# A change to a kernel

A Trainium2 kernel in raw Bass. Each change is traced through the code before it is run; then its result is given, and at the end why.

## The inputs

From the reference program:

~~~python
kernel_name = 'mk_early_fusion_d2_tok_img1024_r4_2afa81'
~~~

The reference program's inputs, by name, type and shape:

~~~text
x: float32 [8, 256, 256, 1]
txt: float32 [8, 32, 256]
L0_tok_Wa: float32 [1024, 1]
L0_tok_ba: float32 [1]
L0_tok_Wd1: float32 [3072, 3]
L0_tok_bd1: float32 [3]
L0_tok_Wd2: float32 [12288, 3]
L0_tok_bd2: float32 [3]
L0_tok_Wd3: float32 [49152, 3]
L0_tok_bd3: float32 [3]
L0_attn_Wq: float32 [256, 256]
L0_attn_bq: float32 [256]
L0_attn_Wk: float32 [256, 256]
L0_attn_bk: float32 [256]
L0_attn_Wv: float32 [256, 256]
L0_attn_bv: float32 [256]
L0_ffn_router_weight: float32 [8, 256]
L0_ffn_correction_bias: float32 [8]
L0_ffn_w_gate: float32 [8, 256, 128]
L0_ffn_w_up: float32 [8, 256, 128]
L0_ffn_w_down: float32 [8, 128, 256]
L0_ffn_sw_gate: float32 [256, 128]
L0_ffn_sw_up: float32 [256, 128]
L0_ffn_sw_down: float32 [128, 256]
L1_attn_Wq: float32 [256, 256]
L1_attn_bq: float32 [256]
L1_attn_Wk: float32 [64, 256]
L1_attn_bk: float32 [64]
L1_attn_Wv: float32 [64, 256]
L1_attn_bv: float32 [64]
L1_attn_Wo: float32 [256, 256]
L1_attn_bo: float32 [256]
L1_ffn_gate_w: float32 [8, 256]
L1_ffn_lb_bias: float32 [8]
L1_ffn_expert_gate_w: float32 [8, 128, 256]
L1_ffn_expert_up_w: float32 [8, 128, 256]
L1_ffn_expert_down_w: float32 [8, 256, 128]
L1_ffn_shared_gate_w: float32 [256, 256]
L1_ffn_shared_up_w: float32 [256, 256]
L1_ffn_shared_down_w: float32 [256, 256]
~~~

## The kernel

This version passes the check below. Parts that the changes do not touch are left out, as marked.

~~~python
from contextlib import ExitStack
import concourse.bass as bass
from concourse import mybir
ALU = mybir.AluOpType
ACT = mybir.ActivationFunctionType
AX_X = mybir.AxisListType.X
F32 = mybir.dt.float32
F32R = mybir.dt.float32r
ds = bass.ds
P = 128
IMGS = 8
RG = P // IMGS
SIDE = 256
D = 256
KC = D // P
ROWS = SIDE // RG
TXT_T = 2
NT = ROWS + TXT_T
TOK = NT * P
POS = TOK // IMGS
GT = 3
# ... lines 22 to 27 stand in the diff
NGQ, HPG, HD = 4, 4, 16
HQ = HPG * POS
KT = 96
NKT = POS // KT
# ... lines 32 to 38 stand in the diff
NSH = NS // 2
NAV = NGQ * NKT
NCK = (3 * (RG * SIDE // 2 // 2 + RG * SIDE // 4 // 4 + RG * SIDE // 8 // 8) + RG * SIDE // 8 // 8) // P
WT_C = NCK * 3 * RG + RG + RG
WCOLS = {0: (9 * KC * P, 9 * KC * P, 9 * D), 1: (10 * KC * P, 10 * KC * P, 10 * D)}
def wait(eng, sem, value):
    if isinstance(value, int) and value <= 0:
        return
    eng.wait_ge(sem, value)
class Own:
    def __init__(self, eng, sem):
        self.eng, self.sem, self.n, self.base = eng, sem, 0, 0
# ... lines 51 to 53 left out
    def settle(self):
        self.eng.wait_ge(self.sem, self.base + self.n)
# ... lines 56 to 62 left out
def build(nc, A, out):
# ... lines 64 to 90 left out
    mv = keep("mv", [P, NT, 2])
    mt = keep("mt", [P, 4, NT])
    rstd = keep("rstd", [P, NT])
    nmr = keep("nmr", [P, NT])
    minus_half = keep("minus_half", [P, 1])
    bqk0 = keep("bqk0", [P, 4])
    bv0 = keep("bv0", [P, D])
    bq1 = keep("bq1", [P, 3])
    bo1 = keep("bo1", [P, D])
# ... lines 100 to 162 left out
    for L in range(2):
# ... lines 164 to 188 left out
    QS = [seq(f"QS{p}", [P, NGQ // 2 * HQ], F32R, cur=k1) for p in range(NQB)]
    KS = [seq(f"KS{p}", [P, NGQ // 2 * POS], F32R, cur=k1) for p in range(NQB)]
    PR = seq("PR", [P, (NRA + NRB) * 3, CW], cur=k1)
    VA = [seq(f"VA{p}", [P, NKT, NGQ, 32], cur=k1) for p in range(2)]
    qf = [seq(f"qf{p}", [P, 3, POS], cur=k1) for p in range(2)]
    qh = seq("qh", [P, 3, POS], F32R, cur=k1)
# ... lines 195 to 205 left out
    yT = seq("yT", [P, NGQ // 2, TOK], cur=k1)
# ... lines 207 to 211 left out
    xnp = at("xnp", [P, 2, GT, D], F32, ak[0])
    a1h = seq("a1h", [P, KC, 3 * P], F32R, cur=ak)
    a1l = seq("a1l", [P, KC, 3 * P], F32R, cur=ak)
    wo = seq("wo", [P, NGQ // 2, D], cur=ak)
    assert 6 * D * 4 <= 2 * KC * 3 * P * 4
    PS = ctx.enter_context(nc.psum_tensor("PS", [P, 8, 512], F32))
    scrH = nc.dram_tensor("scrH", (IMGS, P, 3, POS), F32, kind="Internal").ap()
    scrL = nc.dram_tensor("scrL", (IMGS, P, 3, POS), F32, kind="Internal").ap()
# ... lines 220 to 227 left out
    names = """d_x0 d_x1 t_det t_T t_ev t_acc d_txt d_const d_wd d_bias d_qkv d_small d_w0 d_w1 d_a1 d_wo d_out
        dve_own act_own pool_own var_ready std_ready rstd_ready
        dots_ready dots_sum wex_in wex_ready wts_ready dsc_ready img_done
        const_pool qkv_hi qkv_split rw_split0 rw_split1
        b_xn b_T b_hi b_x b_qk b_dqk b_aqk b_qs b_hb b_v b_vev b_d2 b_dm b_exp b_pt b_ptev b_av b_res
# ... lines 233 to 239 stand in the diff
    for c in "cep":
        for n in ("xn", "T", "hi", "lo"):
            sem(f"{c}_{n}")
    for L in range(2):
        for n in ("lg", "lgT", "lgt", "st", "sig", "lraw", "tot", "sum", "cmb", "gu", "silu", "mul", "ah", "al", "dn", "acc"):
            sem(f"f{L}_{n}")
    assert len(S) < 200, len(S)
    s = S
    block = ctx.enter_context(nc.Block())
    def group_ps(bank):
# ... lines 250 to 255 stand in the diff
            sp.dma_start(x_in[:, n * 8:n * 8 + 8, :], A["x"][:, n * 8:n * 8 + 8, :]).then_inc(s[f"d_x{n}"], 16)
        for n, t in enumerate((ident, same_img, far_mask)):
            sp.dma_start(t[:, :], A["consts"][:, n, :]).then_inc(s["d_const"], 16)
        sp.dma_start(wT[:, :], A["wT"]).then_inc(s["d_wd"], 16)
        sp.dma_start(h[:, ROWS:NT, :], A["txt"]).then_inc(s["d_txt"], 16)
        sp.dma_start(spread[:, :, :], A["spread"]).then_inc(s["d_const"], 16)
        sp.dma_start(halves[:, :], A["halves"]).then_inc(s["d_const"], 16)
        sp.dma_start(lbias[:, :], A["lbias"].broadcast_to([P, 10])).then_inc(s["d_bias"], 16)
        sp.dma_start(qkv_raw[:, :, :, :], A["qkv0"]).then_inc(s["d_qkv"], 16)
        sp.dma_start(bqk0[:, :], A["bqk0"]).then_inc(s["d_small"], 16)
        sp.dma_start(bv0[:, :], A["bv0"].broadcast_to([P, D])).then_inc(s["d_small"], 16)
        sp.dma_start(bq1[:, :], A["bq1"]).then_inc(s["d_small"], 16)
        sp.dma_start(bo1[:, :], A["bo1"].broadcast_to([P, D])).then_inc(s["d_small"], 16)
        sp.dma_start(cb0[:, :], A["cb0"].broadcast_to([P, NE])).then_inc(s["d_small"], 16)
        sp.dma_start(lb1[:, :], A["lb1"].broadcast_to([P, NE])).then_inc(s["d_small"], 16)
        for L in range(2):
            sp.dma_start(rw[L][:, :, :], A[f"rw{L}"]).then_inc(s["d_small"], 16)
        sp.dma_start(a1raw[:, :, :], A["a1"]).then_inc(s["d_a1"], 16)
        sp.dma_start(wo[:, :, :], A["wo1"]).then_inc(s["d_wo"], 16)
        sp.wait_ge(s["dots_ready"], 1)
        sp.dma_start(W_raw[0][:, :], A["w0"]).then_inc(s["d_w0"], 16)
        def minus_ones(p):
            for a in range(2):
                r = TILE * a + MROW
                sp.dma_start(KS[p][r:r + 2, :].bitcast(F32), neg1[:, :]).then_inc(s["d_wo"], 16)
        def stack_out(i):
# ... lines 282 to 322 stand in the diff
        with sp.Fori(0, NG) as g:
            sp.wait_ge(s["f1_acc"], 10 * (g + 1))
            sp.dma_start(out[:, ds(g * GT, GT), :], h[:, ds(g * GT, GT), :]).then_inc(s["d_out"], 16)
        sp.wait_ge(s["d_out"], 16 * NG)
    @block.gpsimd
    def _(pool):
        own = Own(pool, s["pool_own"])
        nc.gpsimd.memset(ones[:, :], 1.0).then_inc(s["const_pool"], 1)
# ... lines 331 to 339 stand in the diff
        pool.wait_ge(s["d_small"], 16 * 8)
        pool.wait_ge(s["qkv_hi"], 2)
        for L in range(2):
            nc.gpsimd.tensor_tensor(rwl[L][:, :, :], rw[L][:, :, :], rwh[L][:, :, :].bitcast(F32), ALU.subtract).then_inc(s["rw_split0"], 1)
        n0 = sum(WCOLS[0]) // NG
        def l0(i):
            pool.wait_ge(s["b_aqk"], 2 * i + 1)
            wait(pool, s["b_d2"], i)
            nc.gpsimd.tensor_tensor(qs[:, :], qsq[:, 0], qsq[:, 1], ALU.add)
            pool.wait_ge(s["b_aqk"], 2 * i + 2)
            nc.gpsimd.tensor_tensor(ks[:, :], ksq[:, 0], ksq[:, 1], ALU.add).then_inc(s["b_qs"], 1)
            pool.wait_ge(s["b_xn"], i + 1)
            for t in range(GT):
                nc.gpsimd.tensor_tensor(h[:, ds(i * GT + t, 1), :].squeeze(1), h[:, ds(i * GT + t, 1), :].squeeze(1), bv0[:, :], ALU.add).then_inc(s["b_hb"], 1)
            pool.wait_ge(s["w_hi0"], i + 1)
            nc.gpsimd.tensor_tensor(W_l[0][:, ds(i * n0, n0)], W_raw[0][:, ds(i * n0, n0)], W_h[0][:, ds(i * n0, n0)].bitcast(F32), ALU.subtract).then_inc(s["w_split0"], 1)
# ... lines 356 to 361 left out
        nc.gpsimd.memset(neg1[:, :], -1.0).then_inc(s["e_const"], 1)
        nc.gpsimd.memset(MX[:, :, :], 0.0).then_inc(s["e_const"], 1)
        def low_halves(i):
            for m in range(3):
                pool.wait_ge(s["e_hi3"], 3 * i + m + 1)
                if m == 0:
                    wait(pool, s["e_out"], 32 * i)
                nc.gpsimd.tensor_tensor(ql[:, m], qf[i % 2][:, m], qh[:, m].bitcast(F32), ALU.subtract).then_inc(s["e_split"], 1)
        low_halves(0)
        for p in range(2):
            own(nc.gpsimd.memset(VA[p][:, :, :, :], 0.0))
        own.settle()
        for p in range(2):
            own(nc.gpsimd.memset(VA[p][0:KT, :, 0::2, HD:HD + 1], 1.0))
            own(nc.gpsimd.memset(VA[p][0:KT, :, 1::2, 0:1], 1.0))
        own(nc.gpsimd.memset(recb[:, :, :], 0.0))
# ... lines 378 to 390 stand in the diff
            pool.wait_ge(s["e_y"], i + 1)
            for q in range(NGQ // 2):
                nc.gpsimd.tensor_tensor(img(yT[:, q, :], i), recb[:, 2 * q, :].rearrange("p (j c) -> p j c", j=NT),
                                        recb[:, 2 * q + 1, :].rearrange("p (j c) -> p j c", j=NT), ALU.add).then_inc(s["e_yt"], 1)
        for it in range(1, IMGS + 3):
            if live(it, -1):
# ... lines 397 to 408 stand in the diff
    @block.scalar
    def _(act):
        A_ = nc.scalar.activation
        for j in range(NCK // 4):
            act.wait_ge(s["t_T"], j + 1)
            A_(detT[:, j * 4 * P:(j + 1) * 4 * P], PS[:, j % 6, :], ACT.Copy).then_inc(s["t_ev"], 1)
        act.wait_ge(s["d_qkv"], 16)
        A_(qkv_h[:, :, :, :], qkv_raw[:, :, :, :], ACT.Copy).then_inc(s["qkv_hi"], 1)
        act.wait_ge(s["d_small"], 16 * 8)
        A_(rwh[0][:, :, :], rw[0][:, :, :], ACT.Copy)
        A_(rwh[1][:, :, :], rw[1][:, :, :], ACT.Copy).then_inc(s["qkv_hi"], 1)
        act.wait_ge(s["wex_in"], 1)
        A_(wex[:, 0:9], wex[:, 0:9], ACT.Exp)
        A_(wex[:, 9:10], lg[:, 9:10], ACT.Exp, scale=-1.0).then_inc(s["wex_ready"], 1)
        act.wait_ge(s["wts_ready"], 1)
        for n in (2, 1, 0):
            c = 3 * (2 - n) + 2
            A_(dsc[n][:, :, :], det[n][:, 2], ACT.Copy, scale=wts[:, c:c + 1]).then_inc(s["dsc_ready"], 1)
        roots = [0]
        def std(a, n):
            roots[0] += 1
            act.wait_ge(s["var_ready"], roots[0])
            A_(rstd[:, a:a + n], mt[:, 0, a:a + n], ACT.Sqrt).then_inc(s["std_ready"], 1)
        std(0, GT)
        n0 = sum(WCOLS[0]) // NG
        def ln_hi(i):
            act.wait_ge(s["b_T"], i + 1)
            wait(act, s["b_v"], i)
            A_(xwh[:, :, :].rearrange("p k (t c) -> p t k c", t=GT), group_ps(2).rearrange("p t (k c) -> p t k c", k=KC), ACT.Copy).then_inc(s["b_hi"], 1)
        def l0(i, prev, cur, nxt):
            if cur:
                wait(act, s["b_qs"], i)
                act.wait_ge(s["b_dqk"], 2 * i + 1)
                A_(qsq[:, :, :], qT[:, :, :], ACT.Square).then_inc(s["b_aqk"], 1)
            if prev:
                act.wait_ge(s["b_pt"], i)
                wait(act, s["b_av"], i - 1)
                A_(PT[:, :, :], PS[:, 7, 0:GW].rearrange("p (t c) -> p t c", t=GT), ACT.Copy).then_inc(s["b_ptev"], 1)
            if cur:
                act.wait_ge(s["b_dqk"], 2 * i + 2)
                A_(ksq[:, :, :], km2[:, :, :], ACT.Square, scale=0.5).then_inc(s["b_aqk"], 1)
                act.wait_ge(s["b_v"], i + 1)
                wait(act, s["b_av"], i)
                A_(v_sb[:, :, :], group_ps(4), ACT.Copy).then_inc(s["b_vev"], 1)
            if nxt:
                ln_hi(i + 1)
            if cur:
                if isinstance(i, int) and i == 0:
                    act.wait_ge(s["d_w0"], 16)
                A_(W_h[0][:, ds(i * n0, n0)], W_raw[0][:, ds(i * n0, n0)], ACT.Copy).then_inc(s["w_hi0"], 1)
# ... lines 459 to 472 left out
        def high(c, g, bank):
            act.wait_ge(s[f"{c}_T"], g + 1)
            A_(xTh[:, :, ds(g * GW, GW)].rearrange("p k (t c) -> p t k c", t=GT), group_ps(bank).rearrange("p t (k c) -> p t k c", k=KC), ACT.Copy).then_inc(s[f"{c}_hi"], 1)
        def logits(L, g, b, bank):
            act.wait_ge(s[f"f{L}_lg"], g + 1)
            A_(lgT[:, b], PS[0:NE, bank, 0:GW], ACT.Copy).then_inc(s[f"f{L}_lgT"], 1)
        def prep(c, off, L=None):
# ... lines 480 to 487 left out
        def sigmoid(L, bank):
            if L == 0:
                act.wait_ge(s["f0_lgt"], NG)
                A_(sc[:, :, :], PS[:, bank, 0:NT * NE].rearrange("p (j e) -> p j e", e=NE), ACT.Sigmoid).then_inc(s["f0_sig"], 1)
            else:
                act.wait_ge(s["f1_lraw"], 1)
                A_(sc[:, :, :], sc[:, :, :], ACT.Sigmoid).then_inc(s["f1_sig"], 1)
        def experts(L, gu):
            ne = 9 + L
            def body(r):
                for k in range(gu * ne):
# ... lines 499 to 501 left out
                    A_(sg[:, b], PS[:, b, 0:GW], ACT.Silu).then_inc(s[f"f{L}_silu"], 1)
                    act.wait_ge(s[f"f{L}_mul"], n + 1)
                    wait(act, s[f"f{L}_dn"], n - 1)
                    A_(ah[:, b], aa[:, b], ACT.Copy).then_inc(s[f"f{L}_ah"], 1)
            turns = NG // gu
            body(0)
            with act.Fori(1, turns) as r:
                body(r)
        act.wait_ge(s["d_a1"], 16)
        A_(a1h[:, :, :], a1raw[:, :, :], ACT.Copy).then_inc(s["e_a1h"], 1)
        prep("c", 2, 0)
        sigmoid(0, 7)
        experts(0, 2)
        std(0, REST)
        prep("e", 0)
# ... lines 517 to 528 stand in the diff
                        ring_free(G, NRA, 0)
                        ring_free(G, NRB, 1)
# ... lines 531 to 543 stand in the diff
                    act.wait_ge(s["e_vt"], i + 1)
                    wait(act, s["e_avt"], (i - 1) * NAV)
                    for kt in range(NKT):
# ... lines 547 to 555 stand in the diff
                        b = SUM_U.index(U)
                        act.wait_ge(s["e_yr"], NGQ * (i + 1))
                        r = 0 if b else HD
                        act.dma_start(scrS[i, :, b::2], yr[i % 3][r:P:32, b::2, :]).then_inc(s["e_so"], 16)
                    if U == SM_U:
                        act.wait_ge(s["e_so"], 32 * (i + 1))
                        wait(act, s["e_rec"], i)
                        act.dma_start(sm[:, :], scrS[i].rearrange("h g q -> (h g q)").rearrange("(p c) -> p c", c=SW)).then_inc(s["e_sums"], 16)
                    if U == RO_U:
                        act.wait_ge(s["e_rec"], i + 1)
                        act.dma_start(scrR[i].rearrange("h g q -> (h g q)").rearrange("(p c) -> p c", c=SW), rec[:, :]).then_inc(s["e_ro"], 16)
                if live(it, 4) and not last_image(it - 4) and U in RB_U and it < IMGS + 2:
                    inverses_in(it - 4, RB_U.index(U))
            if it == IMGS + 1:
                for n in range(len(RB_U)):
                    inverses_in(IMGS - 2, n)
        def inverses_in(i, n):
            hh, b = divmod(n, 2)
            if n == 0:
                act.wait_ge(s["e_ro"], 16 * (i + 1))
                wait(act, s["e_yt"], NGQ // 2 * i)
            r = 32 * hh + HD * b
            act.dma_start(recb[r:r + HD, b::2, :], scrR[i, hh, b::2].unsqueeze(0).broadcast_to([HD, NGQ // 2, POS])).then_inc(s["e_rb"], 16)
        def y_raw(i, n):
# ... lines 580 to 604 stand in the diff
    def _(dve):
        V = nc.vector
        own = Own(dve, s["dve_own"])
        roots = [0]
        def moments(a, n):
            z = slice(a, a + n)
            me, mo = stats[:, z, 1], stats[:, z, 4]
            own(V.tensor_tensor(mt[:, 0, z], me, mo, ALU.add))
            own(V.tensor_tensor(mt[:, 1, z], me, mo, ALU.subtract))
            own(V.tensor_tensor(mt[:, 2, z], stats[:, z, 2], stats[:, z, 5], ALU.add))
            own.settle()
            own(V.tensor_scalar(mv[:, z, 0], mt[:, 0, z], 0.5, None, ALU.mult))
            own(V.scalar_tensor_tensor(out=mt[:, 3, z], in0=mt[:, 1, z], scalar=0.25, in1=mt[:, 1, z], op0=ALU.mult, op1=ALU.mult))
            own.settle()
            own(V.scalar_tensor_tensor(out=mv[:, z, 1], in0=mt[:, 2, z], scalar=1.0 / D, in1=mt[:, 3, z], op0=ALU.mult, op1=ALU.add))
            own.settle()
            V.tensor_scalar(mt[:, 0, z], mv[:, z, 1], LN_EPS, None, ALU.add).then_inc(s["var_ready"], 1)
# ... lines 622 to 626 left out
        src = x_in[:, :, :]
        for n in range(NLV):
# ... lines 629 to 639 left out
            V.tensor_tensor(det[n][:, 1], hv[:, :, 0, :], hv[:, :, 1, :], ALU.add).then_inc(s["t_det"], 1)
            V.tensor_tensor(det[n][:, 2], hv[:, :, 0, :], hv[:, :, 1, :], ALU.subtract).then_inc(s["t_det"], 1)
            if n == NLV - 1:
                V.tensor_tensor(app[n], lv[:, :, 0, :], lv[:, :, 1, :], ALU.add).then_inc(s["t_det"], 1)
            else:
                own(V.tensor_tensor(app[n], lv[:, :, 0, :], lv[:, :, 1, :], ALU.add))
                own.settle()
                src = app[n]
# ... lines 648 to 652 left out
        V.tensor_reduce(lg[:, :], dmul[:, :, :], AX_X, ALU.add).then_inc(s["dots_ready"], 1)
# ... lines 654 to 662 left out
        V.tensor_tensor(e3, l3, wmx[:, :].unsqueeze(2).broadcast_to([P, 3, 3]), ALU.subtract).then_inc(s["wex_in"], 1)
# ... lines 664 to 694 left out
        def bn(j, tile):
            return V.bn_stats(stats[:, ds(j, 1), :].squeeze(1), tile)
# ... lines 697 to 770 left out
        def xn_(c, g, buf):
            for t in range(GT):
                ins = normalise(buf[:, t], g * GT + t)
            ins.then_inc(s[f"{c}_xn"], 1)
        def low(c, g, bank):
            dve.wait_ge(s[f"{c}_hi"], g + 1)
            V.tensor_tensor(xTl[:, :, ds(g * GW, GW)].rearrange("p k (t c) -> p t k c", t=GT), group_ps(bank).rearrange("p t (k c) -> p t k c", k=KC),
                            xTh[:, :, ds(g * GW, GW)].rearrange("p k (t c) -> p t k c", t=GT).bitcast(F32), ALU.subtract).then_inc(s[f"{c}_lo"], 1)
# ... lines 779 to 858 left out
        def experts(L, gu, before_last=None):
            ne = 9 + L
            per = gu * ne
            def gated(n, k):
# ... lines 863 to 865 left out
                V.tensor_tensor(aa[:, b], sg[:, b], PS[:, 2 + b, 0:GW], ALU.mult).then_inc(s[f"f{L}_mul"], 1)
            def low(n, k):
                b = k % 2
                dve.wait_ge(s[f"f{L}_ah"], n + 1)
                wait(dve, s[f"f{L}_dn"], n - 1)
                V.tensor_tensor(al[:, b], aa[:, b], ah[:, b].bitcast(F32), ALU.subtract).then_inc(s[f"f{L}_al"], 1)
            def tile_stats(n, g, t):
                dve.wait_ge(s["f0_acc"], n + 1 - t)
                bn(g * GT + t, h[:, ds(g * GT + t, 1), :].squeeze(1)).then_inc(s["f0_st"], 1)
# ... lines 875 to 914 left out
        moments(REST, GT)
        prep("c", xnc, 2)
        def before_last():
            dve.wait_ge(s["f0_st"], REST)
            moments(0, REST)
            ahead("e", xn1)
        experts(0, 2, before_last)
        for t in range(GT):
            own(bn(REST + t, h[:, REST + t, :]))
# ... lines 924 to 929 stand in the diff
                if live(it, k):
                    i, hf = it - k, c // (NSH // 2)
                    dve.wait_ge(s["e_s"], NSH * i + c + 1)
                    if i == 0 and c == 0:
                        dve.wait_ge(s["e_const"], 2)
                    if c % (NSH // 2) == 0:
# ... lines 936 to 948 stand in the diff
                    wait(dve, s["e_mout"], 32 * (2 * i + b - 1))
                    own(V.tensor_copy(Mh[:, b], PS[0:NSH, 7, 0:P]))
                    own.settle()
                    V.tensor_tensor(Ml[:, b], PS[0:NSH, 7, 0:P], Mh[:, b].bitcast(F32), ALU.subtract).then_inc(s["e_msplit"], 1)
                if U == REC_U and live(it, 3) and not last_image(it - 3):
                    i = it - 3
                    dve.wait_ge(s["e_sums"], 16 * (i + 1))
                    wait(dve, s["e_ro"], 16 * i)
                    V.reciprocal(rec[:, :], sm[:, :]).then_inc(s["e_rec"], 1)
                for n in last_at(it, U):
                    g = Y_G[n]
                    b = (qf[0][:, 0], qf[0][:, 1], qf[0][:, 2], qf[1][:, 0])[g]
                    if n == 0:
                        dve.wait_ge(s["e_split"], 3 * IMGS)
                    dve.wait_ge(s["e_sb"], n + 1)
                    own(V.reciprocal(b, PS[:, 7, 0:POS]))
                    own.settle()
                    dve.wait_ge(s["e_yr"], NGQ * (IMGS - 1) + n + 1)
                    V.scalar_tensor_tensor(out=b, in0=yr[(IMGS - 1) % 3][:, g], scalar=halves[:, g % 2:g % 2 + 1], in1=b, op0=ALU.mult, op1=ALU.mult)\
                        .then_inc(s["e_yl"], 1)
                    if g % 2:
                        a = (qf[0][:, 0], qf[0][:, 2])[g // 2]
# ... lines 971 to 995 stand in the diff
    def _(pe):
        M = nc.tensor.matmul
        def split3(out_, pairs, start=True, stop=True):
            n = len(pairs)
            for c, (wh, wl, xh, xl) in enumerate(pairs):
                M(out_, wh, xh, start=(start and c == 0), stop=False)
                M(out_, wl, xh, start=False, stop=False)
                ins = M(out_, wh, xl, start=False, stop=(stop and c == n - 1))
            return ins
        def warm_up(n):
            for _ in range(n):
                M(PS[:, 6, 0:GW].rearrange("p (t c) -> p t c", t=GT), ones[:, :], same_img[:, :].unsqueeze(1).broadcast_to([P, GT, P]), start=True, stop=True)
# ... lines 1008 to 1017 left out
        def det_dots(j):
            pe.wait_ge(s["t_ev"], j + 1)
            n0, n1 = sizes[0] // P, sizes[1] // P
            for c in range(4 * j, 4 * j + 4):
                a, first, last = (96, 0, n0 - 1) if c < n0 else (48, n0, n0 + n1 - 1) if c < n0 + n1 else (0, n0 + n1, n0 + n1 + 1)
# ... lines 1023 to 1038 left out
        M(PS[:, 7, 0:10], same_img[:, :], lg[:, :], start=True, stop=True).then_inc(s["dots_sum"], 1)
# ... lines 1040 to 1098 left out
        def transpose_group(c, g, buf, bank):
            pe.wait_ge(s[f"{c}_xn"], g + 1)
            for t in range(GT):
                for k in range(KC):
                    at_ = (t % 2) * D + k * P
                    ins = nc.tensor.transpose(PS[:, bank + t // 2, at_:at_ + P], buf[:, t, k * P:k * P + P], ident[:, :])
            ins.then_inc(s[f"{c}_T"], 1)
# ... lines 1106 to 1115 stand in the diff
            pe.wait_ge(s[f"f{L}_lgT"], g + 1)
            for t in range(GT):
                c = (g * GT + t) * NE
                ins = nc.tensor.transpose(PS[:, bank, c:c + NE], lgT[:, b, t * P:t * P + P], ident[0:NE, 0:NE])
            ins.then_inc(s[f"f{L}_lgt"], 1)
        def prep(c, buf, off, L=None):
# ... lines 1122 to 1141 left out
        def experts(L, gu):
# ... lines 1143 to 1161 left out
            def body(r, first=False):
                for k in range(per):
                    n = r * per + k
                    gate_up(n, r * gu + k // ne, k % ne, k)
                    if L == 1 and first and k == 2:
                        pe.wait_ge(s["f1_tot"], 1)
                        M(PS[:, 7, 0:2 * NE], ones[:, :], tot[:, :], start=True, stop=True).then_inc(s["f1_sum"], 1)
# ... lines 1169 to 1171 left out
            with pe.Fori(1, NG // gu) as r:
# ... lines 1173 to 1175 left out
        prep("c", xnc, 2, 0)
        pe.wait_ge(s["w_split0"], NG)
        experts(0, 2)
        prep("e", xn1, 0)
        last = [None]
# ... lines 1181 to 1193 stand in the diff
            g, kt, cc = U // 9, U % 9 // 3, U % 3
            for a in range(2):
                r = slice(TILE * a, TILE * a + MROW + 2)
                ins = M(PS[0:KT, 2 * (U % 2) + a, 0:CW], KS[i % NQB][r, g * POS + kt * KT:g * POS + kt * KT + KT],
                        QS[i % NQB][r, g * HQ + cc * CW:g * HQ + cc * CW + CW], start=True, stop=True, tile_position=(TILE * a, 0))
            ins.then_inc(s["e_st"], 1)
        def row_scores(i, c, bank):
            g = c // (NSH // 2)
            for a in range(2):
                r = slice(TILE * a, TILE * a + MROW)
                ins = M(PS[:, bank + a, 0:POS], QS[i % NQB][r, c * P:c * P + P], KS[i % NQB][r, g * POS:g * POS + POS],
                        start=True, stop=True, tile_position=(TILE * a, 0))
            ins.then_inc(s["e_s"], 1)
        def values(i, n, kt):
            half, a = n // 2, n % 2
            G = i * NU // 3 + half * NKT + kt
            pe.wait_ge(s["e_exp"], 3 * G + 3)
            if n == 0 and kt == 0:
                pe.wait_ge(s["e_va"], i + 1)
            if kt == 0:
# ... lines 1214 to 1221 stand in the diff
            for U in range(NU):
                if live(it, 2):
                    i = it - 2
                    if U == 0:
                        pe.wait_ge(s["e_min0"], 32 * (i + 1))
# ... lines 1227 to 1233 stand in the diff
                    scores(i, U)
                k, c = s_at(U)
                if live(it, k):
                    i = it - k
# ... lines 1238 to 1250 stand in the diff
                    for kt in range(NKT):
                        ins = nc.tensor.transpose(PS[0:KT, 7, kt * P:kt * P + P], qf[(it - 1) % 2][:, 2, kt * KT:kt * KT + KT], ident[:, :])
                    ins.then_inc(s["e_vt"], 1)
                    last[0] = ("e_va", it)
                for n in last_at(it, U):
                    pe.wait_ge(s["e_yr"], NGQ * (IMGS - 1) + n + 1)
                    if n:
                        pe.wait_ge(s["e_yl"], n)
                    else:
                        wait_misc()
                    M(PS[:, 7, 0:POS], spread[:, Y_G[n] % 2], yr[(IMGS - 1) % 3][:, Y_G[n]], start=True, stop=True).then_inc(s["e_sb"], 1)
                if U in MT_U and live(it, 1):
                    b = MT_U.index(U)
                    pe.wait_ge(s["e_mx"], NSH * (it - 1) + NSH // 2 * (b + 1))
                    wait_misc()
                    nc.tensor.transpose(PS[:, 7, 0:P], MX[:, b], ident[:, :]).then_inc(s["e_mT"], 1)
                    last[0] = ("e_msplit", 2 * (it - 1) + b + 1)
# ... lines 1268 to 1311 stand in the diff
def av_at(U):
    return [(k, m // NKT, m % NKT) for k in (3, 2) for m in range(NAV) if AV_U[m] == U + (k - 2) * NU]
def y_at(U):
    return [(k, n) for k, n, kt in av_at(U) if kt == NKT - 1]
def ring_at(G, a):
    return 3 * (NRA + G % NRB if a else G % NRA)
def values_done(G, a):
    i, z = divmod(G, 2 * NKT)
    return i * NAV + z // NKT * 2 * NKT + a * NKT + z % NKT + 1
def last_image(i):
    return i == IMGS - 1
def last_at(it, U):
# ... lines 1324 to 1339 stand in the diff
           L0_attn_Wq, L0_attn_bq, L0_attn_Wk, L0_attn_bk, L0_attn_Wv, L0_attn_bv,
           L0_ffn_router_weight, L0_ffn_correction_bias, L0_ffn_w_gate, L0_ffn_w_up, L0_ffn_w_down,
           L0_ffn_sw_gate, L0_ffn_sw_up, L0_ffn_sw_down,
           L1_attn_Wq, L1_attn_bq, L1_attn_Wk, L1_attn_bk, L1_attn_Wv, L1_attn_bv, L1_attn_Wo, L1_attn_bo,
# ... lines 1344 to 1360 left out
    last = np.concatenate([np.zeros((P - half, RG), np.float32), wa], 0)
# ... lines 1362 to 1395 left out
    ins, A = {}, {}
# ... lines 1397 to 1407 left out
~~~

## The check

Each version is built for the chip and then run in the instruction-level simulator with its race detector on. The run must end, and the outputs must be finite and agree with the reference within bounds. A version can fail by a data race, a semaphore race, a deadlock, NaN or inf, wrong values, a read of memory that it has not written, or a refusal by the build. The simulator fills memory that was never written with NaN and refuses most reads of bytes that still belong to an earlier tile.

## Change 1, to the kernel above

~~~diff
--- before.py
+++ after.py
@@ -22,6 +22,7 @@
 NG = NT // GT
 GW = GT * P
 REST = NT - GT
+HALF = NT // 2
 NE = 8
 LN_EPS = 1e-5
 BIG = 3.0e38
@@ -32,7 +33,7 @@
 CW = 384
 NCH = NGQ * NKT * (HQ // CW)
 NU = NCH // 2
-NRA, NRB = 3, 5
+NRA, NRB = 4, 5
 NQB = 3
 NS = NGQ * HQ // P
 TILE, MROW = 64, 48
@@ -233,7 +234,7 @@
         w_hi0 w_split0 w_hi1 w_split1
         e_const e_a1h e_a1 e_bo
         e_pr e_prev e_split e_out e_in0 e_in1 e_vt e_va e_s e_mx e_mT e_msplit e_mout e_min0 e_min1
-        e_st e_exp e_avt e_yr e_so e_sums e_ro e_rb e_rec p_nm e_y e_yt e_sb e_yl e_hi3
+        e_st e_exp e_avt e_yr e_so e_sums e_ro e_rb e_rec e_y e_yt e_sb e_yl e_hi3
         g_wo g_res""".split()
     for n in names:
         sem(n)
@@ -250,6 +251,17 @@
         return PS[:, bank:bank + 2, :].rearrange("p b (t c) -> p (b t) c", t=2)[:, 0:GT, :]
     def img(t, i):
         return t.rearrange("p (j c) -> p j c", j=NT)[:, :, ds(i * RG, RG)]
+    def stack_in(eng, i, a):
+        eng.wait_ge(s["e_out"], 32 * (i + 1))
+        wait(eng, s["e_st"], (i - 2) * NU)
+        for n, src in enumerate((scrH, scrH, scrL)):
+            r = TILE * a + n * HD
+            eng.dma_start(QS[i % NQB][r:r + HD, :].bitcast(F32).rearrange("d (h q) -> d h q", h=8),
+                         src[i, :, a, :].rearrange("(h d) q -> d h q", d=HD)).then_inc(s[f"e_in{a}"], 16)
+        for n, src in enumerate((scrH, scrL, scrH)):
+            r = TILE * a + n * HD
+            eng.dma_start(KS[i % NQB][r:r + HD, :].bitcast(F32).rearrange("d (g q) -> d g q", g=2),
+                         src[i, a * 2 * HD:(a + 1) * 2 * HD, 2, :].rearrange("(g d) q -> d g q", d=HD)).then_inc(s[f"e_in{a}"], 16)
     @block.sync
     def _(sp):
         for n in range(2):
@@ -282,41 +294,38 @@
             sp.wait_ge(s["e_split"], 3 * (i + 1))
             sp.dma_start(scrH[i], qh[:, :, :].bitcast(F32)).then_inc(s["e_out"], 16)
             sp.dma_start(scrL[i], ql[:, :, :].bitcast(F32)).then_inc(s["e_out"], 16)
-        def stack_in(i, a):
-            if a == 0:
-                sp.wait_ge(s["e_out"], 32 * (i + 1))
-                wait(sp, s["e_st"], (i - 2) * NU)
-            for n, src in enumerate((scrH, scrH, scrL)):
-                r = TILE * a + n * HD
-                sp.dma_start(QS[i % NQB][r:r + HD, :].bitcast(F32).rearrange("d (h q) -> d h q", h=8),
-                             src[i, :, a, :].rearrange("(h d) q -> d h q", d=HD)).then_inc(s[f"e_in{a}"], 16)
-            for n, src in enumerate((scrH, scrL, scrH)):
-                r = TILE * a + n * HD
-                sp.dma_start(KS[i % NQB][r:r + HD, :].bitcast(F32).rearrange("d (g q) -> d g q", g=2),
-                             src[i, a * 2 * HD:(a + 1) * 2 * HD, 2, :].rearrange("(g d) q -> d g q", d=HD)).then_inc(s[f"e_in{a}"], 16)
-        def max_rows(i, b):
+        def max_out(i, b):
             sp.wait_ge(s["e_msplit"], 2 * i + b + 1)
             for n, src in enumerate((Mh, Ml)):
                 sp.dma_start(scrM[i, n, b * NSH:(b + 1) * NSH], src[:, b].bitcast(F32)).then_inc(s["e_mout"], 16)
+        def max_in(i, b):
             sp.wait_ge(s["e_mout"], 32 * (2 * i + b + 1))
             for a in range(2):
                 r, c = TILE * a + MROW, b * NSH + a * (NSH // 2)
                 sp.dma_start(QS[i % NQB][r:r + 2, b * HQ:(b + 1) * HQ].bitcast(F32),
                              scrM[i, :, c:c + NSH // 2].rearrange("n c r -> n (c r)")).then_inc(s[f"e_min{b}"], 16)
-        for it in range(-1, IMGS + 1):
-            if live(it, 1):
-                max_rows(it - 1, 0)
+        stack_out(0)
+        stack_in(sp, 0, 0)
+        stack_out(1)
+        sp.wait_ge(s["e_const"], 2)
+        for p in range(NQB):
+            minus_ones(p)
+        stack_in(sp, 1, 0)
+        stack_in(sp, 1, 1)
+        for it in range(1, IMGS + 1):
+            max_out(it - 1, 0)
+            max_in(it - 1, 0)
+            if live(it, -1) and it > 1:
+                stack_out(it + 1)
+            max_out(it - 1, 1)
+            if live(it, -1) and it > 1:
+                stack_in(sp, it + 1, 0)
+            max_in(it - 1, 1)
+            if it == 1:
+                stack_out(it + 1)
+                stack_in(sp, it + 1, 0)
             if live(it, -1):
-                stack_out(it + 1)
-            if live(it, 1):
-                max_rows(it - 1, 1)
-            if live(it, -1):
-                if it < 0:
-                    sp.wait_ge(s["e_const"], 2)
-                    for p in range(NQB):
-                        minus_ones(p)
-                stack_in(it + 1, 0)
-                stack_in(it + 1, 1)
+                stack_in(sp, it + 1, 1)
         sp.wait_ge(s["e_st"], NU * IMGS)
         sp.wait_ge(s["e_rb"], 16 * 2 * HPG * (IMGS - 1))
         sp.dma_start(W_raw[1][:, :], A["w1"]).then_inc(s["d_w1"], 16)
@@ -331,9 +340,9 @@
         nc.gpsimd.memset(minus_half[:, :], -0.5).then_inc(s["const_pool"], 1)
         nc.gpsimd.memset(cmb[:, :, :], 1.0).then_inc(s["const_pool"], 1)
         def root(g):
-            z = slice(g * GT, g * GT + GT)
+            z = slice(g * HALF, (g + 1) * HALF)
             pool.wait_ge(s["var_ready"], 6 + g + 1)
-            nc.gpsimd.tensor_tensor(rstd[:, z], mt[:, 0, z], minus_half[:, 0:1].broadcast_to([P, GT]), ALU.pow).then_inc(s["rstd_ready"], 1)
+            nc.gpsimd.tensor_tensor(rstd[:, z], mt[:, 0, z], minus_half[:, 0:1].broadcast_to([P, HALF]), ALU.pow).then_inc(s["rstd_ready"], 1)
         pool.wait_ge(s["const_pool"], 3)
         pool.wait_ge(s["qkv_hi"], 1)
         nc.gpsimd.tensor_tensor(qkv_l[:, :, :, :], qkv_raw[:, :, :, :], qkv_h[:, :, :, :].bitcast(F32), ALU.subtract).then_inc(s["qkv_split"], 1)
@@ -378,13 +387,7 @@
         own.settle()
         pool.sem_inc(s["e_const"], 1)
         low_halves(1)
-        pool.wait_ge(s["e_split"], 6)
-        own(nc.gpsimd.memset(PR[96:P, :, :], 0.0))
-        own.settle()
-        pool.sem_inc(s["e_const"], 1)
         pool.wait_ge(s["e_xn"], NG)
-        with pool.Fori(0, NT) as j:
-            nc.gpsimd.tensor_tensor(h[:, ds(j, 1), :].squeeze(1), h[:, ds(j, 1), :].squeeze(1), bo1[:, :], ALU.add).then_inc(s["e_bo"], 1)
         def divide(i):
             pool.wait_ge(s["e_rb"], 16 * 2 * HPG * (i + 1))
             nc.gpsimd.tensor_tensor(recb[:, :, :], yr[i % 3][:, :, :], recb[:, :, :], ALU.mult).then_inc(s["e_y"], 1)
@@ -397,12 +400,15 @@
                 low_halves(it + 1)
             if live(it, 4) and not last_image(it - 4):
                 divide(it - 4)
+            if 3 <= it < 6:
+                for j in range((it - 3) * NG, (it - 2) * NG):
+                    nc.gpsimd.tensor_tensor(h[:, j, :], h[:, j, :], bo1[:, :], ALU.add).then_inc(s["e_bo"], 1)
         pool.wait_ge(s["e_yl"], NGQ + 2)
         n1 = sum(WCOLS[1]) // NG
         root(0)
         for g in range(NG):
-            if g + 1 < NG:
-                root(g + 1)
+            if g == 2:
+                root(1)
             z = slice(g * n1, g * n1 + n1)
             pool.wait_ge(s["w_hi1"], g + 1)
             nc.gpsimd.tensor_tensor(W_l[1][:, z], W_raw[1][:, z], W_h[1][:, z].bitcast(F32), ALU.subtract).then_inc(s["w_split1"], 1)
@@ -517,12 +523,18 @@
         def ring_free(G, ring, a):
             if G >= ring:
                 act.wait_ge(s["e_avt"], values_done(G - ring, a))
+        def high_part(i, m):
+            act.wait_ge(s["e_prev"], 3 * i + m + 1)
+            if m == 0:
+                wait(act, s["e_out"], 32 * i)
+            A_(qh[:, m], qf[i % 2][:, m], ACT.Copy).then_inc(s["e_hi3"], 1)
         def turn(it):
             for U in range(NU):
+                for k, n in y_at(U - 1):
+                    if live(it, k):
+                        y_raw(it - k, n)
                 if live(it, 2):
                     i = it - 2
-                    if U == 0 and it == 2:
-                        act.wait_ge(s["e_const"], 4)
                     act.wait_ge(s["e_st"], i * NU + U + 1)
                     G = (i * NU + U) // 3
                     if U % 3 == 0:
@@ -531,13 +543,9 @@
                     ca, cb = ring_at(G, 0) + U % 3, ring_at(G, 1) + U % 3
                     b = 2 * (U % 2)
                     A_(PR[0:KT, ca:cb + 1:cb - ca, :], PS[0:KT, b:b + 2, 0:CW], ACT.Exp).then_inc(s["e_exp"], 1)
-                if U in PR_U and live(it, -1):
-                    i, m = it + 1, PR_U.index(U)
-                    act.wait_ge(s["e_prev"], 3 * i + m + 1)
-                    if m == 0:
-                        wait(act, s["e_out"], 32 * i)
-                    A_(qh[:, m], qf[i % 2][:, m], ACT.Copy).then_inc(s["e_hi3"], 1)
-                if U == VT_U and live(it, 1):
+                if U - 1 in PR_U and live(it, -1) and it > 0:
+                    high_part(it + 1, PR_U.index(U - 1))
+                if U - 1 == VT_U and live(it, 1):
                     i = it - 1
                     if i == 0:
                         act.wait_ge(s["e_const"], 3)
@@ -547,9 +555,6 @@
                         ins = A_(VA[i % 2][0:KT, kt, :, :].rearrange("p (a x) (b d) -> p a (x b) d", x=2, b=2)[:, :, 0:4:3, :],
                                  PS[0:KT, 7, kt * P + 64:kt * P + P].rearrange("p (a b d) -> p a b d", a=2, b=2), ACT.Copy)
                     ins.then_inc(s["e_va"], 1)
-                for k, n in y_at(U):
-                    if live(it, k):
-                        y_raw(it - k, n)
                 if live(it, 3) and not last_image(it - 3):
                     i = it - 3
                     if U in SUM_U:
@@ -580,25 +585,24 @@
             act.wait_ge(s["e_avt"], NAV * i + NKT * (n + 1))
             wait(act, s["e_y"], i - 2)
             A_(yr[i % 3][:, Y_G[n]], PS[:, 6, 0:POS], ACT.Copy).then_inc(s["e_yr"], 1)
-        for it in range(-1, IMGS + 3):
+        for m in range(3):
+            high_part(0, m)
+        stack_in(act, 0, 1)
+        for m in range(3):
+            high_part(1, m)
+        for it in range(1, IMGS + 3):
             turn(it)
         n1 = sum(WCOLS[1]) // NG
-        for g in range(NG + 3):
-            for t in {NG: (NG - 2, NG - 1)}.get(g, (g - 2,) if 2 <= g < NG else ()):
-                high("p", t, transpose_bank(t))
-            for c in ((), (0,), (1,), (2,), (3,), (4, 5), (), (), ())[g]:
-                if c == 0:
-                    act.wait_ge(s["d_w1"], 16)
+        act.wait_ge(s["d_w1"], 16)
+        for g in range(NG + 2):
+            for c in ((0, 1, 2), (3,), (4,), (5,), (), (), (), ())[g]:
                 z = slice(c * n1, c * n1 + n1)
                 A_(W_h[1][:, z], W_raw[1][:, z], ACT.Copy).then_inc(s["w_hi1"], 1)
             if g < NG:
-                act.wait_ge(s["p_nm"], g + 1)
-                for t in range(GT):
-                    j = g * GT + t
-                    ins = A_(xnp[:, g % 2, t], h[:, j, :], ACT.Identity, bias=nmr[:, j:j + 1], scale=rstd[:, j:j + 1])
-                ins.then_inc(s["p_xn"], 1)
-            if g >= 3:
-                logits(1, g - 3, (g - 3) % 2, router_bank(g - 3))
+                high("p", g, 2 * (g % 3))
+            if g:
+                if g <= NG:
+                    logits(1, g - 1, (g - 1) % 2, 6)
         sigmoid(1, 7)
         experts(1, 3)
     @block.vector
@@ -924,6 +928,12 @@
         own.settle()
         moments(REST, GT)
         prep("e", xn1, 0)
+        def query_rows(i, m):
+            dve.wait_ge(s["e_pr"], 3 * i + m + 1)
+            wait(dve, s["e_split"], 3 * (i - 1))
+            if m == 2:
+                wait(dve, s["e_vt"], i - 1)
+            V.tensor_scalar(qf[i % 2][:, m], PS[:, project_bank(i, m), 0:POS], bq1[:, m:m + 1], (0.25, 0.25, 1.0)[m], ALU.add, ALU.mult).then_inc(s["e_prev"], 1)
         def turn(it):
             for U in range(NU):
                 k, c = s_at(U)
@@ -936,13 +946,8 @@
                         wait(dve, s["e_mT"], 2 * i - 1 + hf)
                     b, z = max_bank(it, c), c % (NSH // 2)
                     V.tensor_reduce(MX[:, hf, z:z + NSH // 2 + 1:NSH // 2], PS[:, b:b + 2, 0:POS], AX_X, ALU.max).then_inc(s["e_mx"], 1)
-                if U in PR_U and live(it, -1):
-                    i, m = it + 1, PR_U.index(U)
-                    dve.wait_ge(s["e_pr"], 3 * i + m + 1)
-                    wait(dve, s["e_split"], 3 * (i - 1))
-                    if m == 2:
-                        wait(dve, s["e_vt"], i - 1)
-                    V.tensor_scalar(qf[i % 2][:, m], PS[:, project_bank(it, m), 0:POS], bq1[:, m:m + 1], (0.25, 0.25, 1.0)[m], ALU.add, ALU.mult).then_inc(s["e_prev"], 1)
+                if U in PR_U and live(it, -1) and it > 0:
+                    query_rows(it + 1, PR_U.index(U))
                 if U in MT_U and live(it, 1):
                     i, b = it - 1, MT_U.index(U)
                     dve.wait_ge(s["e_mT"], 2 * i + b + 1)
@@ -971,25 +976,42 @@
                         dve.wait_ge(s["e_yl"], n + 1 + g // 2)
                         V.tensor_tensor(img(yT[:, g // 2, :], IMGS - 1), a.rearrange("p (j c) -> p j c", j=NT), b.rearrange("p (j c) -> p j c", j=NT), ALU.add)\
                             .then_inc(s["e_yl"], 1)
-        for it in range(-1, IMGS + 3):
+        for m in range(6):
+            query_rows(m // 3, m % 3)
+        for it in range(IMGS + 3):
             turn(it)
         dve.wait_ge(s["e_bo"], NT)
         dve.wait_ge(s["e_pr"], 3 * IMGS)
-        for g in range(NG + 2):
-            if g < NG:
-                z = slice(g * GT, g * GT + GT)
-                dve.wait_ge(s["g_wo"], g + 1)
-                V.tensor_tensor(h[:, z, :], group_ps(2 * (g % 2)), h[:, z, :], ALU.add).then_inc(s["g_res"], 1)
-                dve.wait_ge(s["g_res"], g + 1)
-                for t in range(GT):
-                    own(bn(g * GT + t, h[:, g * GT + t, :]))
-                own.settle()
-                moments(g * GT, GT)
-            if g >= 2:
-                low("p", g - 2, transpose_bank(g - 2))
-            if g < NG:
-                dve.wait_ge(s["rstd_ready"], g + 1)
-                V.scalar_tensor_tensor(out=nmr[:, z], in0=mv[:, z, 0], scalar=-1.0, in1=rstd[:, z], op0=ALU.mult, op1=ALU.mult).then_inc(s["p_nm"], 1)
+        def residual(g):
+            z = slice(g * GT, g * GT + GT)
+            dve.wait_ge(s["g_wo"], g + 1)
+            V.tensor_tensor(h[:, z, :], group_ps(2 * (g % 3)), h[:, z, :], ALU.add).then_inc(s["g_res"], 1)
+            dve.wait_ge(s["g_res"], g + 1)
+            for t in range(GT):
+                own(bn(g * GT + t, h[:, g * GT + t, :]))
+        def half_moments(n):
+            own.settle()
+            moments(n * HALF, HALF)
+        def ready_rows(g):
+            dve.wait_ge(s["rstd_ready"], g // (NG // 2) + 1)
+            wait(dve, s["p_T"], g - 1)
+            xn_("p", g, xnp[:, g % 2])
+        for g in range(NG // 2):
+            residual(g)
+        half_moments(0)
+        residual(3)
+        ready_rows(0)
+        residual(4)
+        ready_rows(1)
+        low("p", 0, 0)
+        residual(5)
+        half_moments(1)
+        ready_rows(2)
+        low("p", 1, 2)
+        for g in range(3, NG):
+            ready_rows(g)
+            low("p", g - 1, 2 * ((g - 1) % 3))
+        low("p", NG - 1, 2 * ((NG - 1) % 3))
         bias_logits()
         experts(1, 3)
     @block.tensor
@@ -1106,10 +1128,7 @@
         def router(L, c, g, bank):
             pe.wait_ge(s[f"{c}_lo"], g + 1)
             pe.wait_ge(s[f"{c}_hi"], g + 1)
-            if bank < 6:
-                pe.wait_ge(s["g_res"], NG)
-            else:
-                wait(pe, s[f"f{L}_lgT"], g)
+            wait(pe, s[f"f{L}_lgT"], g)
             split3(PS[0:NE, bank, 0:GW], [(rwh[L][:, k], rwl[L][:, k], xTh[:, k, ds(g * GW, GW)], xTl[:, k, ds(g * GW, GW)]) for k in range(KC)])\
                 .then_inc(s[f"f{L}_lg"], 1)
         def router_back(L, g, b, bank):
@@ -1181,13 +1200,11 @@
         def wait_misc():
             if last[0] is not None:
                 wait(pe, s[last[0][0]], last[0][1])
-        def project(i, m, it):
-            bank = project_bank(it, m)
-            if bank == 7:
+        def project(i, m):
+            bank = project_bank(i, m)
+            if i > 1:
                 wait_misc()
                 last[0] = ("e_prev", 3 * i + m + 1)
-            else:
-                wait(pe, s["e_prev"], 3 * (i - 1) + m + 1)
             split3(PS[:, bank, 0:POS].rearrange("p (j c) -> p j c", j=NT),
                    [(a1h[:, k, m * P:m * P + P], a1l[:, k, m * P:m * P + P], img(xTh[:, k, :], i), img(xTl[:, k, :], i)) for k in range(KC)]).then_inc(s["e_pr"], 1)
         def scores(i, U):
@@ -1214,8 +1231,8 @@
                 wait(pe, s["e_yr"], NGQ * i + n)
             c0 = ring_at(G, a)
             for hh in range(HPG):
-                ins = M(PS[32 * hh:32 * hh + 32, 6, 0:POS], VA[i % 2][:, kt, Y_G[n], :],
-                        PR[:, c0:c0 + 3, :].rearrange("p c w -> p (c w)")[:, hh * POS:hh * POS + POS],
+                ins = M(PS[32 * hh:32 * hh + 32, 6, 0:POS], VA[i % 2][0:KT, kt, Y_G[n], :],
+                        PR[0:KT, c0:c0 + 3, :].rearrange("p c w -> p (c w)")[:, hh * POS:hh * POS + POS],
                         start=(kt == 0), stop=(kt == NKT - 1), tile_position=(0, 32 * hh))
             ins.then_inc(s["e_avt"], 1)
         def turn(it):
@@ -1227,7 +1244,6 @@
                         if it == 2:
                             pe.wait_ge(s["d_wo"], 16 * (1 + 2 * NQB))
                             pe.wait_ge(s["e_mx"], NSH + S_LEAD)
-                            pe.wait_ge(s["e_prev"], 3 * 3)
                     if U == NU // 2:
                         pe.wait_ge(s["e_min1"], 32 * (i + 1))
                     wait(pe, s["e_exp"], i * NU + U - 1)
@@ -1238,13 +1254,15 @@
                     if c == 0:
                         pe.wait_ge(s["e_in0"], 16 * 6 * (i + 1))
                         pe.wait_ge(s["e_in1"], 16 * 6 * (i + 1))
+                        if i == 0:
+                            pe.wait_ge(s["e_prev"], 6)
                     wait(pe, s["e_mx"], NSH * i + c - (1 if early(it) else 0))
                     row_scores(i, c, max_bank(it, c))
                 for k, n, kt in av_at(U):
                     if live(it, k):
                         values(it - k, n, kt)
-                if U in PR_U and live(it, -1):
-                    project(it + 1, PR_U.index(U), it)
+                if U in PR_U and live(it, -1) and it > 0:
+                    project(it + 1, PR_U.index(U))
                 if U == VT_U and live(it, 1):
                     pe.wait_ge(s["e_prev"], 3 * it)
                     wait_misc()
@@ -1268,44 +1286,53 @@
         pe.wait_ge(s["e_a1"], 1)
         pe.wait_ge(s["e_lo"], NG)
         pe.wait_ge(s["e_hi"], NG)
-        for it in range(-1, IMGS + 3):
+        for m in range(6):
+            project(m // 3, m % 3)
+        pe.wait_ge(s["e_prev"], 6)
+        warm_up(WARM)
+        last[0] = ("e_prev", 6)
+        for it in range(IMGS + 3):
             turn(it)
         warm_up(3)
         pe.wait_ge(s["e_yt"], NGQ // 2 * (IMGS - 1))
         pe.wait_ge(s["e_yl"], NGQ + 2)
-        for g in range(NG + 3):
-            if g < NG:
-                wait(pe, s["g_res"], g - 1)
-                for t in range(GT):
-                    j = g * GT + t
-                    b = 2 * (g % 2) + t // 2
-                    for q in range(NGQ // 2):
-                        ins = M(PS[:, b, (t % 2) * D:(t % 2) * D + D], yT[:, q, j * P:j * P + P], wo[:, q, :], start=(q == 0), stop=(q == NGQ // 2 - 1))
-                ins.then_inc(s["g_wo"], 1)
-            for t in {NG: (NG - 2, NG - 1)}.get(g, (g - 2,) if 2 <= g < NG else ()):
-                if transpose_bank(t) == 4:
-                    wait(pe, s["p_lo"], t)
-                else:
-                    pe.wait_ge(s["g_res"], NG - 1)
-                transpose_group("p", t, xnp[:, t % 2], transpose_bank(t))
-            if 4 <= g < NG + 1:
-                router_back(1, g - 4, g % 2, 7)
-            if g == NG + 2:
-                router_back(1, NG - 3, 1, 7)
-            if 3 <= g < NG + 3:
-                router(1, "p", g - 3, router_bank(g - 3))
-        router_back(1, NG - 2, 0, 7)
+        def out_project(g):
+            wait(pe, s["g_res"], g - 2)
+            for t in range(GT):
+                j = g * GT + t
+                b = 2 * (g % 3) + t // 2
+                for q in range(NGQ // 2):
+                    ins = M(PS[:, b, (t % 2) * D:(t % 2) * D + D], yT[:, q, j * P:j * P + P], wo[:, q, :], start=(q == 0), stop=(q == NGQ // 2 - 1))
+            ins.then_inc(s["g_wo"], 1)
+        def late_transposes(g):
+            if g < 3:
+                pe.wait_ge(s["g_res"], g + 4)
+            else:
+                pe.wait_ge(s["p_lo"], g - 2)
+            transpose_group("p", g, xnp[:, g % 2], 2 * (g % 3))
+        for g in range(NG - 1):
+            out_project(g)
+        late_transposes(0)
+        out_project(NG - 1)
+        late_transposes(1)
+        for g in range(NG):
+            router(1, "p", g, 6)
+            if g + 2 < NG:
+                late_transposes(g + 2)
+            if g:
+                router_back(1, g - 1, (g - 1) % 2, 7)
         router_back(1, NG - 1, 1, 7)
         pe.wait_ge(s["w_split1"], NG)
         experts(1, 3)
     ctx.close()
-PR_U = [10, 12, 14]
-VT_U = 8
-MT_U = [6, 16]
-SUM_U, SM_U, REC_U, RO_U, RB_U = [6, 7], 11, 14, 16, list(range(4, 12))
-S_LEAD = 4
+PR_U = [0, 4, 8]
+VT_U = 9
+MT_U = [5, 13]
+SUM_U, SM_U, REC_U, RO_U, RB_U = [9, 10], 14, 16, 17, list(range(4, 12))
+S_LEAD = 6
+WARM = 8
 Y_G = [0, 2, 1, 3]
-AV_U = [6, 7, 10, 11, 12, 13, 15, 17, 19, 20, 21, 22]
+AV_U = [10, 11, 12, 14, 15, 16, 19, 20, 21, 23, 24, 25]
 def s_at(U):
     c = S_LEAD + U
     return (1, c) if c < NSH else (0, c - NSH)
@@ -1324,16 +1351,12 @@
     if it < IMGS + 1:
         return []
     return [n for k in (2, 3) if last_image(it - k) for kk, n in y_at(U - 2) if kk == k]
-def transpose_bank(g):
-    return 4 if g < NG - 1 else 0
-def router_bank(g):
-    return 6 if g < NG - 2 else 2 + g - (NG - 2)
 def early(it):
     return it < 2
 def max_bank(it, c):
     return (4, 0)[c % 2] if early(it) else 4
-def project_bank(it, m):
-    return (2, 3, 7)[m] if early(it) else 7
+def project_bank(i, m):
+    return ((2, 3, 7), (4, 5, 6))[i][m] if i < 2 else 7
 def live(it, back):
     return 0 <= it - back < IMGS
 def kernel(x, txt, L0_tok_Wa, L0_tok_ba, L0_tok_Wd1, L0_tok_bd1, L0_tok_Wd2, L0_tok_bd2, L0_tok_Wd3, L0_tok_bd3,
~~~

### Trace

1. The hunks, in order.
- Constants: `HALF = NT // 2` = 9; `NRA` 3→4, so PR gains 3·384·4 = 4608 bytes per partition. `p_nm` leaves the semaphore list.
- `stack_in(eng, i, a)` becomes shared by two DMA queues (QS, KS, `e_in0`, `e_in1`).
- SP: `max_out`/`max_in` split, new order of `stack_out`, `stack_in`.
- Pool: `root` on halves; the PR[96:P] memset and the fourth `e_const` go; the `bo1` adds move into turns 3 to 5.
- ACT: `high_part`; `y_raw`, VA copy and high halves run one unit later; late normalise removed.
- DVE: `query_rows`, new residual and normalise tail.
- PE: `project(i, m)`, `values` on 0:KT, new tail with banks 2·(g%3).
- Schedule: `PR_U` [0,4,8], `VT_U` 9, `MT_U` [5,13], `AV_U`, `S_LEAD` 6, `project_bank(i, m)`.

2. Numbers: NT=18, NG=6, POS=288, NU=18, NKT=3, NAV=12, NS=36, NSH=18. With S_LEAD=6, `s_at(U)` gives image it-1, c=6..17 for U=0..11, then image it, c=0..5 for U=12..17. Starting PE and DVE turns at it=0 therefore covers image 0 fully. ACT starts at it=1; at it=0 each of its branches would need k=-1 with `it > 0`, or a positive k, so nothing is skipped.

3. PR space: the growth is 4608 bytes, and the total cannot be formed since most `seq` and `at` lines are left out. No finding.

4. Does the ring of 4 stall? ACT at U=3j waits for values of G-4, a=0. Absolute units, with the previous image's values read from `AV_U`: at U=0 m=2 (12, below 18); U=3 (21) m=6 at 19; U=6 (24) m=7 at 20; U=9 (27) m=8 at 21; U=12 m=0 at 10; U=15 m=1 at 11. Ring B, five deep: 15, 16, 23, 24, 25, then 14 for U=15. PE can pass unit U+1 without exp U, because `scores` waits only `i * NU + U - 1`. All are reached in time.

5. Bank 6 hand-over: `y_at` is non-empty at U=12, 16 for k=2 and at U=3, 7 for k=3. ACT evacuates at 13, 17, 4, 8. The next accumulations start at 14, 19 (U=1), 23 (U=5) and next U=10, with `wait(pe, s["e_yr"], NGQ * i + n)`. `y_at(17)` is empty, so the shift by one drops nothing.

6. PR rows 96..127 are no longer zeroed. `values` now reads `VA[i % 2][0:KT, ...]` and `PR[0:KT, ...]`, and ACT writes `PR[0:KT, ...]`. No unwritten row is read. `e_const` now reaches 3, and only waits for 2 and 3 remain. Closed.

7. Initial projections: images 0 and 1 use banks (2,3,7) and (4,5,6), six different ones, after `e_lo` and `e_hi` reach NG. DVE reads each after `e_pr`; PE then waits `e_prev` ≥ 6 before `warm_up(WARM)` writes bank 6. `last[0] = ("e_prev", 6)` is already met. For these images the m=2 wait on `e_vt` is for -1 or 0 and is skipped. Closed.

8. `e_in1` now takes increments from two queues: `stack_in(act, 0, 1)` and `stack_in(sp, 1, 1)`. PE waits `16 * 6 * (i + 1)`, 96 for image 0. Can image 1's increments help meet it? SP's image 1 loads wait `e_out` ≥ 64, which needs image 1's qh, which ACT writes after it has issued, not completed, its six DMAs. The Trainium skill's DMA page says that two DMAs in flight on one semaphore can fill a count before the first has landed. So an early pass of this wait is possible on some schedule; whether it happens depends on six earlier DMAs lagging the whole chain of image 1. It stays as a possible fault.

9. Turn it=1 on PE, around the V transpose. Project calls: U=0 project(2,0), U=4 project(2,1), U=8 project(2,2). `project_bank(2, m)` is 7, so `if i > 1:` runs: `wait_misc()` and then `last[0] = ("e_prev", 3 * i + m + 1)`. After U=8 that is ("e_prev", 9). The maximum transpose at U=5 set `e_msplit`, but project(2,2) has overwritten it.

10. At U=9, still it=1, PE enters `if U == VT_U and live(it, 1):`. First `pe.wait_ge(s["e_prev"], 3 * it)` asks 3, met. Then `wait_misc()` asks `e_prev` ≥ 9. The transposes of `qf[0][:, 2]` and `ins.then_inc(s["e_vt"], 1)` stand after it. So `e_vt` is still 0 here; this block is its only printed increment.

11. Who brings `e_prev` to 9? The six initial rows give 6; query_rows(2,0) and query_rows(2,1) at U=0 and 4 give 8; query_rows(2,2) at DVE's U=8 gives 9. Before its `tensor_scalar`, that call runs `if m == 2: wait(dve, s["e_vt"], i - 1)` with i=2, so it waits `e_vt` ≥ 1.

12. Does another increment or a skip break this? `wait` skips only integer values ≤ 0, and 1 is not skipped. `e_vt` is raised only by PE's U=9 block. PE runs its stream in order and stands at `e_prev` ≥ 9; DVE stands at `e_vt` ≥ 1. Each waits for the other. The before version had `VT_U = 8` ahead of `PR_U = [10, 12, 14]`, so `e_vt` came first; the new order reverses that. The cycle is real also as data: qf[0][:, 2] holds image 0's V, which the transpose has yet to read.

13. Is it=1, U=8 reached? SP: max_out(0,0) needs `e_msplit` ≥ 1. DVE makes that at U=5 after PE's transpose at U=5, which waits `e_mx` ≥ 9; chunk c=6+U reaches 8 at U=2. MX, bank 7 and `e_prev` 8 (U=4) are all served earlier. query_rows(2,0) and (2,1) need `e_split` ≥ 3, which Pool gives after ACT's high_part(0). Nothing found stops the engines sooner.

14. The tail, briefly: residual(0) to (5) alternate three bank pairs with PE waiting `g_res` ≥ g-2, and late_transposes(0) waits `g_res` ≥ 4 for bank 0, after out_project(3) has been read. `bo1` adds run 3·6 = 18 times, matching `e_bo` ≥ NT. No earlier failure arises there, since it follows the turns.

15. Ranking: the `e_prev`/`e_vt` cycle in turn 1 holds on every schedule. The `e_in1` sharing is met earlier, at it=0, but is only a possible overlap. The forecast is a hang: PE at `wait_misc()` for `e_prev` 9, DVE in query_rows(2,2) for `e_vt` 1, with the other engines then starving.

Verdict before the run: it deadlocks (chance of passing: 3 in 100).

### Result

The version failed with a semaphore race.

~~~text
SemaphoreRace: SP (I-224) increments semaphore 166:e_in1 from 96 to 112 and is not ordered after PE (I-6417)'s wait for it >= 96, which can be met by Activation (I-1086) (incremented it to 16), Activation (I-1087) (incremented it to 32), Activation (I-1088) (incremented it to 48), Activation (I-1089) (incremented it to 64), Activation (I-1090) (incremented it to 80), Activation (I-1091) (incremented it to 96) and also by Activation (I-1087) (incremented it to 32), Activation (I-1088) (incremented it to 48), Activation (I-1089) (incremented it to 64), Activation (I-1090) (incremented it to 80), Activation (I-1091) (incremented it to 96) and this update: on hardware the wait may pass after either.
~~~

## Why change 1 failed

Another version passed the same check. Against the failing version (the hunks that bear on the fault; 2 others are left out):

~~~diff
--- before.py
+++ after.py
@@ -233,7 +233,7 @@
         b_xn b_T b_hi b_x b_qk b_dqk b_aqk b_qs b_hb b_v b_vev b_d2 b_dm b_exp b_pt b_ptev b_av b_res
         w_hi0 w_split0 w_hi1 w_split1
         e_const e_a1h e_a1 e_bo
-        e_pr e_prev e_split e_out e_in0 e_in1 e_vt e_va e_s e_mx e_mT e_msplit e_mout e_min0 e_min1
+        e_pr e_prev e_split e_out e_in0 e_in1 e_in2 e_in3 e_vt e_va e_s e_mx e_mT e_msplit e_mout e_min0 e_min1
         e_st e_exp e_avt e_yr e_so e_sums e_ro e_rb e_rec e_y e_yt e_sb e_yl e_hi3
         g_wo g_res""".split()
     for n in names:
@@ -257,11 +257,11 @@
         for n, src in enumerate((scrH, scrH, scrL)):
             r = TILE * a + n * HD
             eng.dma_start(QS[i % NQB][r:r + HD, :].bitcast(F32).rearrange("d (h q) -> d h q", h=8),
-                         src[i, :, a, :].rearrange("(h d) q -> d h q", d=HD)).then_inc(s[f"e_in{a}"], 16)
+                         src[i, :, a, :].rearrange("(h d) q -> d h q", d=HD)).then_inc(s[f"e_in{a + 2 * (i % 2)}"], 16)
         for n, src in enumerate((scrH, scrL, scrH)):
             r = TILE * a + n * HD
             eng.dma_start(KS[i % NQB][r:r + HD, :].bitcast(F32).rearrange("d (g q) -> d g q", g=2),
-                         src[i, a * 2 * HD:(a + 1) * 2 * HD, 2, :].rearrange("(g d) q -> d g q", d=HD)).then_inc(s[f"e_in{a}"], 16)
+                         src[i, a * 2 * HD:(a + 1) * 2 * HD, 2, :].rearrange("(g d) q -> d g q", d=HD)).then_inc(s[f"e_in{a + 2 * (i % 2)}"], 16)
     @block.sync
     def _(sp):
         for n in range(2):
@@ -1252,8 +1252,8 @@
                 if live(it, k):
                     i = it - k
                     if c == 0:
-                        pe.wait_ge(s["e_in0"], 16 * 6 * (i + 1))
-                        pe.wait_ge(s["e_in1"], 16 * 6 * (i + 1))
+                        for a in range(2):
+                            pe.wait_ge(s[f"e_in{a + 2 * (i % 2)}"], 16 * 6 * (i // 2 + 1))
                         if i == 0:
                             pe.wait_ge(s["e_prev"], 6)
                     wait(pe, s["e_mx"], NSH * i + c - (1 if early(it) else 0))
@@ -1325,8 +1325,8 @@
         pe.wait_ge(s["w_split1"], NG)
         experts(1, 3)
     ctx.close()
-PR_U = [0, 4, 8]
-VT_U = 9
+PR_U = [0, 4, 9]
+VT_U = 8
 MT_U = [5, 13]
 SUM_U, SM_U, REC_U, RO_U, RB_U = [9, 10], 14, 16, 17, list(range(4, 12))
 S_LEAD = 6
~~~

`e_in1` counts two queues' DMAs. `stack_in(act, 0, 1)` raises it by six DMAs, 16 to 96, for image 0; `stack_in(sp, 1, 1)` raises the same semaphore for image 1. PE waits `16 * 6 * (i + 1)` = 96. SP's loads need `e_out` ≥ 64, hence ACT's `high_part(1, m)`. ACT has issued its loads by then, but no wait shows that they landed. If I-1086 is late, the other five and SP's I-224 also give 96. The deciding rule is in the message: different increments can meet the wait.

The Trainium skill's DMA page gives the same hazard on trn2 and asks for one semaphore per in-flight slot. A chip could therefore be harmed: `row_scores` may read `QS[0]` or `KS[0]` rows that have not landed.

The repair gives alternate images separate semaphores and waits for `16 * 6 * (i // 2 + 1)`. Image i+2 reuses a pair only after `max_out(i, 1)`, whose `e_msplit` follows PE's row scores of image i. That cures the reported race.

The earlier kernel shared `e_in1` across images, but on SP alone. That single queue does not by itself order the loads' increments, since the DMA page says one issuing engine's completions are not FIFO. There PE passed its wait for image i at U=14, before `project(i + 1, 2)` in the same unit, and SP's loads for image i+1 need the `e_split` and `e_out` counts that follow that projection, so their increments were ordered after the wait.

The trace in hindsight. Step 15 went wrong: "is met earlier, at it=0, but is only a possible overlap". Step 8 had found the reported wait and both increments. Step 15 assumed that the checker needs the bad schedule to happen, although the check lists a semaphore race as a failure in itself, and image 0's wait comes before turn 1. Step 8 also overstated the condition: "six earlier DMAs lagging". One late DMA and one SP increment suffice, since 5·16 + 16 = 96.

The cycle of steps 9 to 12 follows from the printed code: PE wants `e_prev` 9 before it raises `e_vt`, and DVE's `query_rows(2, 2)` wants `e_vt` 1. It would come after the reported race; that hang is not run. The passing version lacks it: `VT_U = 8` now stands before the 9 in `PR_U = [0, 4, 9]`, so the V transpose comes before `project(2, 2)`.

To carry over. When a change lets a second queue issue DMAs that raise an already shared semaphore, check whether a wait's count can be filled by the later batch while one DMA of the earlier batch is outstanding; rank that race at its wait, ahead of a deadlock that comes later.
